# A change to a kernel

A Trainium2 kernel in raw Bass. Each change is traced through the code before it is run; then its result is given, and at the end why.

## The inputs

From the reference program:

~~~python
kernel_name = 'mk_macaron_d2_jaxref_r4_3aaf96'
~~~

The reference program's inputs, by name, type and shape:

~~~text
L0_attn_x: float32 [8, 512, 256]
L0_attn_Wq: float32 [256, 256]
L0_attn_Wk: float32 [256, 256]
L0_attn_Wv: float32 [512, 256]
L0_attn_Wg: float32 [512, 256]
L0_attn_Wgk1: float32 [32, 256]
L0_attn_Wgk2: float32 [256, 32]
L0_attn_bgk2: float32 [256]
L0_attn_Wout: float32 [256, 512]
L0_attn_rms_w: float32 [128]
L0_ffn_w12: float32 [8, 512, 256]
L0_ffn_w3: float32 [8, 256, 256]
L0_ffn_shared_w1: float32 [1024, 256]
L0_ffn_shared_w2: float32 [1024, 256]
L0_ffn_shared_w3: float32 [256, 1024]
L0_ffn_router_w: float32 [8, 256]
L0_ffn_expert_bias: float32 [8]
L1_attn_w_qkv: float32 [768, 256]
L1_attn_b_qkv: float32 [768]
L1_attn_w_out: float32 [256, 256]
L1_attn_b_out: float32 [256]
L1_ffn_W1: float32 [1024, 256]
L1_ffn_b1: float32 [1024]
L1_ffn_W2: float32 [256, 1024]
L1_ffn_b2: float32 [256]
~~~

## The kernel

This version passes the check below. Parts that the changes do not touch are left out, as marked.

~~~python
from contextlib import ExitStack
import concourse.bass as bass
from concourse import mybir
P = 128
D = 256
KT = D // P
NSEQ, SEQ = 8, 512
TPS = SEQ // P
EPS = 1e-5
WS = 64.0
HS = 16.0
NE, HE = 8, 256
HSH = 1024
SU, EU = HSH // P, HE // P
TOPK = 2
REGION = NSEQ * SEQ + P
# ... lines 17 to 22 stand in the diff
RELUS = 4
H, DK, DV = 4, 64, 128
GPAIR = H // 2
# ... lines 26 to 30 left out
QB, KB = 32, 64
NB = SEQ // QB
BPT = P // QB
HG = AH // 4
HALVES = 2
# ... lines 36 to 38 left out
AX = mybir.AxisListType
F32 = mybir.dt.float32
F16 = mybir.dt.float16
I32 = mybir.dt.int32
# ... lines 43 to 46 left out
assert LCH * NSEQ * LPS == sum(LATER.values()) and LCH <= TPS * D
class Space:
# ... lines 49 to 55 stand in the diff
        if n == name:
            return slice(at, at + w)
        at += w
NCONST = sum(CONST_COLS.values())
def ds(at, n):
    return bass.ds(at, n)
def build(nc, T, out):
    ctx = ExitStack()
    with ctx:
        def sb(name, shape, dt=F32):
            return ctx.enter_context(nc.sbuf_tensor(name, shape, dt))
# ... lines 67 to 74 left out
        def const(name):
            return consts[:, const_at(name)]
# ... lines 77 to 86 left out
        later = pair("later", sum(LATER.values()))
# ... lines 88 to 99 left out
        rows = sb("rows", [P, 5 * D + NE])
        bgk_row, b2_row, bo_row = (rows[:, n * D:(n + 1) * D] for n in range(3))
        bv_row = rows[:, 3 * D:5 * D]
        ebias_row = rows[:, 5 * D:]
# ... lines 104 to 112 stand in the diff
        rstd = sb("rstd", [P, TPS])
        tsum, thr = sb("tsum", [P, 2]), sb("thr", [P, 2, 2])
        eps = sb("eps", [P, TPS])
        neghalf = sb("neghalf", [P, 4 * TPS])
# ... lines 117 to 156 left out
        mv_ready, rstd_ready, xn_ready = sem("mv_ready"), sem("rstd_ready"), sem("xn_ready")
# ... lines 158 to 161 left out
        pool_stood = sem("pool_wait_stood_alone")
        stood = sem("wait_stood_alone")
        def names(prefix, text):
            return {n: sem(f"{prefix}_{n}") for n in text.split()}
        S = []
        for n, kind in enumerate(SUBLAYERS):
            text = {
                "ffn0": "router_ready scores_ready gate_step mask_ready pos_ready base_set rows_ready gate_set scattered0 "
# ... lines 170 to 176 stand in the diff
                       "gate_ready gate_done gate_scaled o_ready sq_ready ss_ready orstd_step orstd_ready og_ready ogt_ready "
                       "ogt_hi ogt_lo y_ready y_taken",
# ... lines 179 to 186 left out
        N0 = lambda n: n * NSEQ
        def earlier(n):
            return SUBLAYERS[:n].count("ffn0")
# ... lines 190 to 204 left out
        def ffn0_space():
# ... lines 206 to 218 left out
            m.onehot, m.picked = r([TOPK, TPS * NE]), r([TOPK, TPS * NE])
            m.gate, m.scatter_rows = r([2, TOPK, TPS]), r([2, TOPK, TPS], I32)
# ... lines 221 to 227 stand in the diff
            m.table = r([2 * TILES + NE], I32)
            return m
        def later_stage():
            return yg[:, :, :].rearrange("p t d -> p (t d)")[:, 0:LCH]
        def later_chunks(g):
            if not isinstance(g, int):
                return (2, 3, g * 2 + 2), (SU, SU, g * 2 + 3)
            if g < 2:
                return (1, 2, g * 3), (4, 5, g * 3 + 1), (SU, SU, g * 3 + 2)
# ... lines 237 to 247 stand in the diff
            return isinstance(g, int) and g == 0
        def is_second(g):
            return isinstance(g, int) and g == 1
        def second_last(g):
            return isinstance(g, int) and g == NSEQ - 2
        def after_ffn0(n):
            return n > 0 and SUBLAYERS[n - 1] == "ffn0"
# ... lines 255 to 287 left out
        def win_space():
# ... lines 289 to 296 left out
            m.p = r([TPS, BPT * KT * 2, KB])
            m.pt = r([2, BPT * KT, P])
# ... lines 299 to 307 stand in the diff
            if t >= lag:
                return g, u, t - lag
# ... lines 310 to 312 left out
        def windows(half, hg):
            first = half * (NB // HALVES) * QB
            return bass.AP(values, first * D + hg * P, [[D, KB], [QB * D, NB // HALVES], [1, P]])
        block = ctx.enter_context(nc.Block())
        def each_sequence(eng, body, peel=False):
            with eng.Fori(0, NSEQ // 2 - peel) as i:
                for u in range(2):
                    body(2 * i + u, u)
            if peel:
                for u in range(2):
                    body(NSEQ - 2 + u, u)
# ... lines 324 to 326 left out
        def each_tile(eng, step, depth, done=0):
            first = 8
            for i in range(done, first):
                tile_at(step, i)
            with eng.Fori(first // 4, TILES // 4) as b:
                for u in range(4):
                    step(4 * b + u, b, u, lambda back: True)
            for i in range(TILES // 4 * 4, TILES + depth):
                tile_at(step, i)
        def in_slot(v):
            return 16 * len(range(v, TILES, 4))
# ... lines 338 to 362 left out
        def _(sp):
            sp.dma_start(consts[:], T["consts"]).then_inc(small_loaded, 16)
            xd = T["x"].rearrange("(t p) d -> p t d", p=P)
            sp.dma_start(x[:, 0:TPS, :], xd[:, 0:TPS, :]).then_inc(x_loaded[0], 16)
            sp.dma_start(rows[:], T["rows"]).then_inc(small_loaded, 16)
            sp.dma_start(cols[:], T["cols"]).then_inc(small_loaded, 16)
            for m, (name, n) in enumerate(loads):
                if m >= NST:
                    sp.wait_ge(w_lo_done, m - NST + 1)
                sp.dma_start(stage[:, m % NST, 0:n], T[name]).then_inc(staged[m % NST], 16)
                if m == FIRST + 1:
                    sp.dma_start(x[:, TPS:, :], xd[:, TPS:, :]).then_inc(x_loaded[1], 16)
# ... lines 375 to 381 stand in the diff
                if not earlier(n):
                    staging_left(sp)
                    for c in range(NSEQ * LPS):
                        if c:
                            sp.wait_ge(later_lo_done, c)
                        sp.dma_start(later_stage(), T["w_later"][:, c * LCH:(c + 1) * LCH]).then_inc(later_in, 16)
                sp.wait_ge(s["tab_ready"], 1 + 3 * earlier(n))
                for e in range(NE):
                    row = sp.value_load(m.table[0:1, 2 * TILES + e:2 * TILES + e + 1], min_val=0, max_val=ROWS - P)
                    sp.dma_start(expert_x[ds(row, P), :], m.zeros).then_inc(s["zero_filled"], 16)
                sp.wait_ge(s["zero_filled"], 16 * (DUMP + NE) * (1 + earlier(n)))
                sp.wait_ge(s["tab_ready"], 3 * (1 + earlier(n)))
                for r in range(TOPK):
                    sp.wait_ge(s[f"scattered{r}"], 16 * (NSEQ + G0) * TPS)
                def step(i, b, u, has):
                    if has(0):
                        row = sp.value_load(m.table[0:1, ds(i, 1)], min_val=0, max_val=ROWS - P)
# ... lines 399 to 409 stand in the diff
                for at in (0, PAD + SEQ):
                    sp.dma_start(values.ap()[at:at + PAD, :], m.vz[0][0:PAD, 0].rearrange("p a b -> p (a b)")).then_inc(s["padded"], 16)
                sp.wait_ge(s["padded"], 32)
                def body(g, u):
                    sp.wait_ge(s["v_copied"], (g + 1) * HALVES)
                    if g:
                        for half in range(HALVES):
                            sp.wait_ge(s[f"v_in{half}"], 32 * g)
                    sp.dma_start(values.ap()[PAD:PAD + SEQ, :].rearrange("(t p) d -> p t d", p=P), m.vrow).then_inc(s["v_out"], 16)
                    if g >= 2:
                        sp.wait_ge(s["c_ready"], TPS * (g - 1))
                    sp.wait_ge(s["v_out"], 16 * (g + 1))
                    for half in range(HALVES):
                        for hg in range(2):
                            rows_ = slice(hg * KB, (hg + 1) * KB)
                            blks = slice(half * (NB // HALVES), (half + 1) * (NB // HALVES))
                            sp.dma_start(m.vz[u][rows_, blks, hg],
                                         windows(half, hg)).then_inc(s[f"v_in{half}"], 16)
# ... lines 428 to 441 left out
        def _(pool):
# ... lines 443 to 445 left out
            def rstd_of(m):
                pool.wait_ge(mv_ready, m + 1)
                nc.gpsimd.tensor_tensor(rstd[:], mv[:, :, 1], eps[:], ALU.add).then_inc(rstd_step, 1)
                pool.wait_ge(rstd_step, m + 3)
                nc.gpsimd.tensor_tensor(rstd[:], rstd[:], neghalf[:, 0:TPS], ALU.pow).then_inc(rstd_ready, 1)
            def work_left(n):
                if n:
# ... lines 453 to 512 stand in the diff
                            nc.gpsimd.indirect_dma_start(
                                expert_x[:, :], bass.IndirectOffsetOnAxis(m.scatter_rows[:, u, r, t:t + 1], 0),
                                m.xn[u][:, t, :], None).then_inc(s[f"scattered{r}"], 16)
                    pool.wait_ge(s["scattered1"], 16 * TPS * ((g + G0) + 1))
                def body(g, u):
                    if not second_last(g):
                        rstd_of(g + N0(n) + 2)
                    dispatch(g + 1, 1 - u)
# ... lines 521 to 533 stand in the diff
                    nc.gpsimd.tensor_tensor(m.orstd, m.ss, eps[:, 0:1, None].broadcast_to([P, 2, TPS * H // 2]), ALU.add).then_inc(s["orstd_step"], 1)
                    pool.wait_ge(s["orstd_step"], g + 1)
                    nc.gpsimd.tensor_tensor(m.orstd, m.orstd, neghalf.rearrange("p (a b) -> p a b", a=2), ALU.pow).then_inc(s["orstd_ready"], 1)
                    pool.wait_ge(s["orstd_ready"], g + 1)
                    for j in range(2):
                        pool.wait_ge(s["gate_done"], g * TPS + 2 * j + 2)
# ... lines 540 to 554 stand in the diff
                nc.gpsimd.tensor_tensor(m.hb, bq_col[:, :, None].broadcast_to([P, KT, 2]),
                                        const("heads")[:, None, :].broadcast_to([P, KT, 2]), ALU.mult)
                nc.gpsimd.memset(m.k[:, :, :, 0:PAD], 0.0)
                nc.gpsimd.memset(m.k[:, :, :, PAD + SEQ:], 0.0).then_inc(s["zeroed"], 1)
                def normalize(g, t):
                    pool.wait_ge(s["rl_ready"], g * TPS + t + 1)
                    nc.gpsimd.tensor_tensor(m.p[:, t], m.p[:, t],
                                            m.rl[:, t % 2, :, None].broadcast_to([P, BPT * KT * 2, KB]), ALU.mult).then_inc(s["norm_ready"], 1)
# ... lines 563 to 591 left out
            nc.gpsimd.tensor_scalar(b2_row, b2_row, 0.5, None, ALU.mult).then_inc(ready0, 1)
            nc.gpsimd.tensor_scalar(rms_col, rms_col, WS, None, ALU.mult).then_inc(ready0, 1)
            pool.wait_ge(ready0, 2)
            for w in (xt_hi, xt_lo):
                nc.gpsimd.memset(w[:, :, :, 0:PAD], 0.0)
# ... lines 597 to 604 stand in the diff
            def halves_hi(which):
                for m in which:
# ... lines 607 to 610 left out
            def later_hi(c):
                act.wait_ge(later_in, 16 * (c + 1))
                nc.scalar.activation(later[0][:, ds(c * LCH, LCH)], later_stage(), ACT.Copy, scale=WS).then_inc(later_hi_done, 1)
# ... lines 614 to 616 left out
            def ffn0(n):
                s, m = S[n], ffn0_space()
                G0, T0 = earlier(n) * NSEQ, earlier(n) * TILES
                def body(g, u):
                    def hi(k):
                        act.wait_ge(s["prod_ready"], (g + G0) * SU + k + 3)
                        if k == 0:
                            act.wait_ge(s["y_ready"], (g + G0) * 2 + 2)
                        nc.scalar.activation(m.h_hi[:, k, :], m.prod[:, k % PRODS, :], ACT.Copy).then_inc(s["h_hi_ready"], 1)
                    if is_first(g):
                        scores(0)
                    elif not is_last(g) and not is_second(g):
                        scores(g + 1)
                    for k in range(SU):
                        act.wait_ge(s["up_ready"], (g + G0) * SU + k + 1)
                        act.wait_ge(s["prod_ready"], (g + G0) * SU + k + 1)
                        nc.scalar.activation(m.silu[:, k % 2, :], ps[:, up_bank(g, k), :], ACT.Silu, scale=1 / WS).then_inc(s["silu_ready"], 1)
                        if k >= 1:
                            hi(k - 1)
                        if is_first(g) and k == 6:
                            xt_hi_of(N0(n) + 1, 1)
                        if is_second(g) and k == 1:
                            xt_hi_of(N0(n) + 2, 0)
                        if is_second(g) and k == 4:
                            scores(2)
                        for at, _, c in later_chunks(g):
                            if at == k and not earlier(n):
                                later_hi(c)
                    hi(SU - 1)
                    if is_first(g):
                        scores(1)
                    elif is_last(g):
                        xt_hi_of(N0(n + 1), 0)
                    elif not second_last(g):
                        xt_hi_of(g + N0(n) + 2, u)
                    for at, _, c in later_chunks(g):
                        if at == SU and not earlier(n):
                            later_hi(c)
# ... lines 655 to 703 left out
            def gla(n):
# ... lines 705 to 730 left out
                def body(g, u):
                    act.wait_ge(s["kt_ready"], g + 1)
                    nc.scalar.activation(m.kt.rearrange("p c a k -> p (c a k)"),
                                         ps[:, 4:6, :].rearrange("p a b -> p (a b)")[:, 0:(TPS - 1) * GPAIR * P], ACT.Copy).then_inc(s["kt_copied"], 1)
                    if not is_last(g):
                        low_keys(g + 1)
                        softplus(g + 1)
                    for j in range(2):
                        act.wait_ge(s["o_ready"], g * 2 + j + 1)
                        nc.scalar.activation(flat(m.squares[:, j]), ps[:, 2 * j:2 * j + 2, :].rearrange("p a b -> p (a b)"), ACT.Square,
                                             scale=DV ** -0.5).then_inc(s["sq_ready"], 1)
                    if not is_last(g):
                        queries(g + 1)
                        exps(g + 1)
                    for c in range(TPS):
                        act.wait_ge(s["gate_ready"], g * TPS + c + 1)
                        nc.scalar.activation(m.gate[:, c // 2, :, c % 2].rearrange("p h a d -> p h (a d)"),
                                             ps[:, GGATE[c], :].rearrange("p (h x) -> p h x", h=2), ACT.Silu, scale=1 / WS).then_inc(s["gate_done"], 1)
                    def turned_hi(j):
                        act.wait_ge(s["ogt_ready"], g * 2 + j + 1)
                        nc.scalar.activation(flat(m.o_hi[:, j]), ps[:, 2 * j:2 * j + 2, :].rearrange("p a b -> p (a b)"), ACT.Copy).then_inc(s["ogt_hi"], 1)
                    if not is_last(g):
                        values(g + 1, GV, range(TPS - 1))
                    turned_hi(0)
                    if not is_last(g):
                        xt_hi_of(g + N0(n) + 2, u, GXT)
                        values(g + 1, GV, range(TPS - 1, TPS))
                    turned_hi(1)
# ... lines 759 to 767 left out
            def win(n):
# ... lines 769 to 801 left out
                def step(g, u):
                    for t in range(TPS):
                        if t == 2 and not is_last(g):
                            xt_hi_of(g + N0(n) + 2, u)
                        if has_turn(g, t, 2):
                            g2, _, t2 = turns_back(g, u, t, 2)
# ... lines 808 to 841 left out
        def _(dve):
# ... lines 843 to 881 left out
            def ln_scale(m, at, first=False, into=xn):
# ... lines 883 to 886 left out
                for t in range(TPS):
                    ins = nc.vector.tensor_scalar(into[:, t, 0:D], x[:, ds(at + t, 1), :].rearrange("p a d -> p (a d)"),
                                                  mv[:, t, 0:1], rstd[:, t:t + 1], ALU.subtract, ALU.mult)
                ins.then_inc(xn_ready, 1)
            def xt_lo_of(m, u, b=0):
                dve.wait_ge(xt_hi_ready, m + 1)
# ... lines 893 to 906 stand in the diff
                dve.wait_ge(s["combined"], q + 1 + G0)
                dve.sem_inc(stood, 1)
# ... lines 909 to 912 left out
            def ffn0(n):
                s, m = S[n], ffn0_space()
# ... lines 915 to 921 stand in the diff
                    dve.sem_inc(s["prod_ready"], 2)
                if not earlier(n):
                    dve.sem_inc(s["y_taken"], 2)
                if not earlier(n):
                    dve.sem_inc(s["rows_ready"], 1)
                nc.vector.tensor_scalar(m.base, const("regions"), -1.0, None, ALU.add).then_inc(s["base_set"], 1)
                dve.wait_ge(s["base_set"], 1 + earlier(n))
                def route(g, u):
                    step = [0]
                    def link(ins):
                        step[0] += 1
                        ins.then_inc(s["gate_step"], 1)
                        dve.wait_ge(s["gate_step"], (g + G0) * GSTEPS + step[0])
# ... lines 935 to 960 left out
                    def place():
# ... lines 962 to 964 left out
                        link(nc.vector.tensor_tensor(m.base, m.base, ps[:, 0, 96:96 + NE], ALU.add))
                        link(nc.vector.tensor_tensor(
                            m.picked, m.onehot, m.row.rearrange("p t e -> p (t e)")[:, None, :].broadcast_to([P, TOPK, TPS * NE]), ALU.mult))
# ... lines 968 to 974 stand in the diff
                def body(g, u):
                    compare, choose, pick, place = route(g + 1, 1 - u)
                    def lo(k):
                        dve.wait_ge(s["h_hi_ready"], (g + G0) * SU + k + 1)
                        nc.vector.tensor_tensor(m.h_lo[:, k, :], m.prod[:, k % PRODS, :], m.h_hi[:, k, :],
                                                ALU.subtract).then_inc(s["h_lo_ready"], 1)
                    def take(half):
                        dve.wait_ge(s["y_ready"], (g + G0) * 2 + half + 3)
                        xs = x[:, ds(g * TPS + 2 * half, 2), :]
                        nc.vector.scalar_tensor_tensor(out=xs, in0=ps[:, 6 + half, :].rearrange("p (t d) -> p t d", t=2),
                                                       scalar=0.5 / (WS * HS), in1=xs, op0=ALU.mult,
                                                       op1=ALU.add).then_inc(s["y_taken"], 1)
                    def routing(k):
# ... lines 988 to 1003 left out
                        elif second_last(g):
# ... lines 1005 to 1009 left out
                            elif k == 2:
                                place()
# ... lines 1012 to 1018 stand in the diff
                                (compare, choose, pick)[k]()
                            elif k == 4:
                                place()
                    if is_first(g):
                        first = route(0, 0)
# ... lines 1024 to 1050 left out
                    elif not is_first(g) and not second_last(g):
                        for r in range(TOPK):
                            dve.wait_ge(s[f"scattered{r}"], 16 * TPS * ((g + G0) + 1))
                        ln_scale(g + N0(n) + 2, (g + 2) * TPS, into=m.xn[u])
                    take(0)
                    if is_last(g):
# ... lines 1057 to 1065 stand in the diff
                        place()
                        for r in range(TOPK):
                            dve.wait_ge(s[f"scattered{r}"], 16 * TPS * (G0 + 1))
# ... lines 1069 to 1077 left out
                def tabulate(part):
                    nt = NSEQ * TPS
                    def link(ins):
                        done[0] += 1
                        ins.then_inc(s["tab_step"], 1)
                        dve.wait_ge(s["tab_step"], done[0] + earlier(n) * TAB_STEPS)
                    if part == 0:
                        link(nc.vector.tensor_tensor(m.count, m.base, const("regions"), ALU.subtract))
# ... lines 1086 to 1097 left out
                    if part == 2:
                        link(nc.vector.tensor_reduce(m.sums[:, 0], m.over, AX.X, ALU.add))
                        link(nc.vector.tensor_tensor(m.over, m.over, m.jump[:, None, :].broadcast_to([P, TILES, NE]), ALU.mult))
                    if part == 3:
                        link(nc.vector.tensor_reduce(m.sums[:, 1], m.over, AX.X, ALU.add))
# ... lines 1103 to 1123 stand in the diff
                        j, v = i - 1, (u - 1) % 2
                        dve.wait_ge(s["tile_silu"], j + 1 + T0)
                        if not isinstance(j, int) or j >= 2:
                            dve.wait_ge(s["th_turned"], j - 1 + T0)
                        nc.vector.scalar_tensor_tensor(out=m.t_prod[:, v], in0=ps[:, 2 + v, HE:2 * HE],
                                                       scalar=m.tile_x[:, (u - 1) % 4, D:D + 1], in1=m.t_silu[:, v],
                                                       op0=ALU.mult, op1=ALU.mult).then_inc(s["tile_prod"], 1)
                    if has(2):
                        j, v = i - 2, u % 2
                        dve.wait_ge(s["th_hi"], j + 1 + T0)
# ... lines 1134 to 1141 left out
                                                ALU.mult).then_inc(s["tile_y"], 1)
# ... lines 1143 to 1145 left out
                dve.wait_ge(s["tile_y"], TILES + T0)
# ... lines 1147 to 1181 left out
            def gla(n):
# ... lines 1183 to 1198 left out
                def scaled(g):
                    up, down = (a.rearrange("p a (c t) -> p a c t", t=P) for a in (m.up, m.down))
                    dve.wait_ge(s["exps_ready"], g * 2 + 1)
                    nc.vector.tensor_tensor(m.f, up[:, :, 0:TPS - 1, P - 1], up[:, :, 1:TPS, MID], ALU.mult).then_inc(s["f_step"], 1)
                    dve.wait_ge(s["f_step"], g * 3 + 1)
                    nc.vector.memset(up[:, :, :, MID], 1.0).then_inc(s["f_step"], 1)
                    dve.wait_ge(s["exps_ready"], g * 2 + 2)
                    nc.vector.memset(down[:, :, :, MID], 1.0).then_inc(s["f_step"], 1)
                    dve.wait_ge(s["qk_copied"], (g + 1) * 2 * GPAIR)
                    dve.wait_ge(s["f_step"], g * 3 + 3)
                    nc.vector.tensor_tensor(m.q, m.q, m.up, ALU.mult).then_inc(s["q_ready"], 1)
                    nc.vector.tensor_tensor(m.k, m.k, m.down, ALU.mult).then_inc(s["k_ready"], 1)
                STEPS = 5
                def chain(g):
                    step = [0]
                    def link(ins):
                        step[0] += 1
                        ins.then_inc(s["s_step"], 1)
                        dve.wait_ge(s["s_step"], g * STEPS + step[0])
# ... lines 1218 to 1229 left out
                def body(g, u):
# ... lines 1231 to 1254 left out
                    for j in range(2):
# ... lines 1256 to 1258 left out
                        nc.vector.tensor_tensor(flat(m.o_lo[:, j]), ps[:, 2 * j:2 * j + 2, :].rearrange("p a b -> p (a b)"),
                                                flat(m.o_hi[:, j]), ALU.subtract).then_inc(s["ogt_lo"], 1)
                    for half in range(2):
                        dve.wait_ge(s["y_ready"], g * 2 + half + 1)
                        xs = x[:, ds(g * TPS + 2 * half, 2), :]
                        nc.vector.scalar_tensor_tensor(out=xs, in0=ps[:, GY[half], :].rearrange("p (t d) -> p t d", t=2),
                                                       scalar=1 / WS, in1=xs, op0=ALU.mult, op1=ALU.add).then_inc(s["y_taken"], 1)
                    dve.wait_ge(s["y_taken"], g * 2 + 4)
                    dve.sem_inc(x_updated, 1)
                def second_last_(g):
# ... lines 1269 to 1278 stand in the diff
                s, m = S[n], win_space()
                dve.wait_ge(s["zeroed"], 1)
                sc = ps[:, 2:4, :].rearrange("p a (b k) -> p (a b) k", k=KB)
                def softmax(g, t):
                    dve.wait_ge(s["sc_ready"], g * TPS + t + 1)
                    nc.vector.tensor_reduce(m.mx, sc, AX.X, ALU.max).then_inc(s["mx_ready"], 1)
# ... lines 1285 to 1290 left out
                def sums(g, u, t):
# ... lines 1292 to 1326 left out
                nc.vector.scalar_tensor_tensor(out=m.brow[32:33, :], in0=rows[32:33, 2 * D:4 * D], scalar=WS, in1=m.brow[32:33, :],
                                               op0=ALU.mult, op1=ALU.subtract).then_inc(s["bias_lo"], 1)
                xt_lo_of(N0(n) + 1, 1, WXT)
                dve.wait_ge(xn_ready, N0(n) + 2)
# ... lines 1331 to 1336 left out
                    ct_lo(g, u, t)
                take(NSEQ - 1)
# ... lines 1339 to 1345 stand in the diff
            xt_lo_of(0, 0)
            ternary()
# ... lines 1348 to 1352 left out
        def _(pe):
# ... lines 1354 to 1357 left out
            def both(w, sl):
# ... lines 1359 to 1371 left out
            def ffn0(n):
                s, m = S[n], ffn0_space()
                G0, T0 = earlier(n) * NSEQ, earlier(n) * TILES
# ... lines 1375 to 1397 left out
                def body(g, u):
# ... lines 1399 to 1445 left out
                        pe.wait_ge(s["tile_y"], TILES + T0)
# ... lines 1447 to 1497 left out
                            pe.wait_ge(s["tile_y"], j - 1 + T0)
# ... lines 1499 to 1511 left out
            def l1ffn(n):
                s = S[n]
                h_hi, h_lo, _ = l1ffn_space()
# ... lines 1515 to 1548 left out
            def gla(n):
# ... lines 1550 to 1586 left out
                def body(g, u):
# ... lines 1588 to 1591 left out
                    for c in range(TPS):
                        sl = slice(c * P, (c + 1) * P)
                        for p in range(GPAIR):
                            for h in range(2):
                                rows_ = slice(h * DK, (h + 1) * DK)
# ... lines 1597 to 1615 left out
                    for c in range(TPS - 1):
                        at = c * GPAIR * DV
                        for p in range(GPAIR):
                            for h in range(2):
                                rows_ = slice(h * DK, (h + 1) * DK)
# ... lines 1621 to 1625 left out
                    for c in range(TPS):
# ... lines 1627 to 1630 left out
                        for p in range(GPAIR):
# ... lines 1632 to 1634 left out
                            if c:
                                for h in range(2):
                                    rows_ = slice(h * DK, (h + 1) * DK)
# ... lines 1638 to 1698 left out
            def win(n):
# ... lines 1700 to 1792 left out
                def step(g, u):
                    for t in range(TPS):
# ... lines 1795 to 1797 left out
                        if has_turn(g, t, 2):
                            g2, _, t2 = turns_back(g, u, t, 2)
# ... lines 1800 to 1829 left out
            nc.tensor.matmul(ps[:, 7, 0:2], const("ones"), tsum[:], start=True, stop=True).then_inc(tern_sum, 1)
# ... lines 1831 to 1835 left out
def constants(np):
# ... lines 1837 to 1840 left out
    c = {
# ... lines 1842 to 1846 left out
        "window": np.where((kk >= q) & (kk <= q + 2 * PAD), 0.0, MASKED),
        "heads": p % 32 // AD == np.arange(2)[None, :],
        "rowsel": p % 32 == 0,
# ... lines 1850 to 1855 stand in the diff
    def tiles(w):
        k, n = w.shape
        return np.ascontiguousarray(w.reshape(k // P, P, n).transpose(1, 0, 2).reshape(P, -1))
# ... lines 1859 to 1867 left out
    later = {
        "w_up": tiles(a["L0_ffn_w12"].reshape(-1, D).T),
        "w_dn": tiles(a["L0_ffn_w3"].transpose(0, 2, 1).reshape(-1, D)),
        "g_qk": tiles(np.concatenate([a["L0_attn_Wq"], a["L0_attn_Wk"]]).T),
        "g_v": tiles(a["L0_attn_Wv"].T),
        "g_g": tiles(a["L0_attn_Wg"].reshape(GPAIR, 2, DV, D).transpose(1, 0, 2, 3).reshape(H * DV, D).T),
# ... lines 1874 to 1902 left out
~~~

## The check

Each version is built for the chip and then run in the instruction-level simulator with its race detector on. The run must end, and the outputs must be finite and agree with the reference within bounds. A version can fail by a data race, a semaphore race, a deadlock, NaN or inf, wrong values, a read of memory that it has not written, or a refusal by the build. The simulator fills memory that was never written with NaN and refuses most reads of bytes that still belong to an earlier tile.

## Change 1, to the kernel above

~~~diff
--- before.py
+++ after.py
@@ -17,6 +17,8 @@
 TILES = NSEQ * SEQ * TOPK // P + NE - 1
 DUMP = TILES - NSEQ * SEQ * TOPK // P
 ROWS = NE * REGION + DUMP * P
+TOKENS = NSEQ * SEQ
+RW = D + 2
 FF = 1024
 FU = FF // P
 PRODS = 4
@@ -49,7 +51,8 @@
     pass
 SUBLAYERS = ("ffn0", "gla", "ffn0", "l1ffn", "win", "l1ffn")
 CONST_COLS = {"ident": 128, "ones": 128, "causal": 128, "cumref": 128, "tri": NE * NE,
-              "window": 64, "heads": 2, "heads_ws": 2, "rowsel": 1, "iota": TILES, "regions": NE}
+              "window": 64, "heads": 2, "heads_ws": 2, "rowsel": 1, "iota": TILES, "regions": NE,
+              "home": TOPK * NSEQ * TPS, "nowhere": 1}
 def const_at(name):
     at = 0
     for n, w in CONST_COLS.items():
@@ -104,9 +107,7 @@
         cols = sb("cols", [P, FU + 2 * KT + 1])
         b1_col, bq_col, bk_col = cols[:, 0:FU], cols[:, FU:FU + KT], cols[:, FU + KT:FU + 2 * KT]
         rms_col = cols[:, FU + 2 * KT:]
-        xn = sb("xn", [P, TPS, D + 1])
-        expert_rows = sb("expert_rows", [P, TOPK, (NSEQ + 2) * TPS])
-        gather_rows = sb("gather_rows", [P, 2, TOPK, TPS], I32)
+        xn = sb("xn", [P, TPS, RW])
         yg = sb("yg", [P, TPS, D])
         stats = sb("stats", [P, TPS, 6])
         mv = sb("mv", [P, TPS, 2])
@@ -170,7 +171,7 @@
                         "scattered1 up_ready silu_ready prod_ready h_hi_ready h_lo_ready y_ready y_taken "
                         "zeros_set zero_filled tab_step tab_ready tile_in0 tile_in1 tile_in2 tile_in3 tile_turned "
                         "tile_hi tile_lo tile_up tile_silu tile_prod th_turned th_hi th_lo tile_down tile_y tile_out0 "
-                        "tile_out1 tile_out2 tile_out3 rows_step gathered0 gathered1 combined",
+                        "tile_out1 tile_out2 tile_out3 first_even first_odd both_even both_odd combined",
                 "l1ffn": "up_ready relu_ready h_hi_ready h_lo_ready y_ready y_taken bias_added",
                 "gla": "stacked t_ready t_hi t_lo qk_ready qk_copied logits_ready lb_ready soft_step g_ready v_ready v_copied "
                        "kt_ready kt_copied cum_ready exps_ready f_step q_ready k_ready at_ready masked st_ready s_step "
@@ -221,7 +222,8 @@
             m.base = r([NE])
             m.count, m.tiles, m.end, m.jump = (r([NE]) for _ in range(4))
             m.more = r([NE, NSEQ * TPS])
-            m.tile_x, m.zeros = r([4, D + 1]), r([D + 1])
+            m.tile_x, m.zeros = r([4, RW]), r([RW])
+            m.homes = r([TILES], I32)
             m.xn = (xn, m.tile_x)
             m.over, m.sums = r([TILES, NE]), r([2, TILES])
             m.before = r([NE, NE])
@@ -237,11 +239,17 @@
             if g == NSEQ - 2:
                 return (0, 1, g * 2 + 2), (3, 3, g * 2 + 3)
             return ()
+        def back(n, which, odd):
+            return S[n][f"{which}_{('even', 'odd')[odd]}"]
+        def back_by(n, q, odd):
+            return 8 * (q - odd) + 16 + 8 * NSEQ * earlier(n)
         def yg_buffers(n):
             if "ffn0" in SUBLAYERS[n:]:
                 return [yg[:, :, :]]
             at = Carve(wup[0])
             return [at([TPS, D]), at([TPS, D])]
+        def routed_rows(q, r):
+            return routed[r * TOKENS + q * SEQ:r * TOKENS + (q + 1) * SEQ, :].rearrange("(t p) d -> p t d", p=P)
         def is_last(g):
             return isinstance(g, int) and g == NSEQ - 1
         def is_first(g):
@@ -299,9 +307,8 @@
             m.c_hi, m.c_lo = r([2, KT, SEQ], F16), r([2, KT, SEQ], F16)
             m.mx, m.sum, m.rl = r([BPT * KT * 2]), r([2, BPT * KT * 2]), r([2, BPT * KT * 2])
             return m
-        STORE_LAG = 6
-        expert_x = nc.dram_tensor("expert_x", (ROWS, D + 1), F32, kind="Internal").ap()
-        expert_y = nc.dram_tensor("expert_y", (TILES * P, D), F32, kind="Internal").ap()
+        expert_x = nc.dram_tensor("expert_x", (ROWS, RW), F32, kind="Internal").ap()
+        routed = nc.dram_tensor("routed", (TOPK * TOKENS + P, D), F32, kind="Internal").ap()
         values = nc.dram_tensor("values", (SEQ + 2 * PAD, D), F32, kind="Internal")
         WXT = 4
         def turns_back(g, u, t, lag):
@@ -375,7 +382,7 @@
             def ffn0(n):
                 s, m = S[n], ffn0_space()
                 G0, T0 = earlier(n) * NSEQ, earlier(n) * TILES
-                sp.wait_ge(s["zeros_set"], 1 + earlier(n))
+                sp.wait_ge(s["zeros_set"], 2 + 2 * earlier(n))
                 for d in range(DUMP):
                     at = NE * REGION + d * P
                     sp.dma_start(expert_x[at:at + P, :], m.zeros).then_inc(s["zero_filled"], 16)
@@ -399,11 +406,14 @@
                         if not isinstance(i, int) or i >= 4:
                             sp.wait_ge(s["tile_prod"], i - 3 + T0)
                         sp.dma_start(m.tile_x[:, u, :], expert_x[ds(row, P), :]).then_inc(s[f"tile_in{u}"], 16)
-                    if has(STORE_LAG):
-                        j, v = i - STORE_LAG, (u - STORE_LAG) % 4
-                        sp.wait_ge(s["tile_y"], j + 1 + T0)
-                        sp.dma_start(expert_y[ds(j * P, P), :], m.t_y[:, v, :]).then_inc(s[f"tile_out{v}"], 16)
-                each_tile(sp, step, STORE_LAG)
+                each_tile(sp, step, 0)
+                for v in range(4):
+                    sp.wait_ge(s[f"tile_out{v}"], in_slot(v) * (1 + earlier(n)))
+                buffers = yg_buffers(n + 1)
+                for q in range(NSEQ):
+                    if q >= len(buffers):
+                        sp.wait_ge(s["combined"], q + 1 - len(buffers) + G0)
+                    sp.dma_start(buffers[q % len(buffers)], routed_rows(q, 0)).then_inc(back(n, "first", q % 2), 16)
             def win(n):
                 s, m = S[n], win_space()
                 sp.wait_ge(s["zeroed"], 2)
@@ -453,60 +463,37 @@
                     pool.wait_ge(x_updated, N0(n))
                 else:
                     staging_left(pool)
-            def gather_first(n, q, u, buffers):
-                s, G0 = S[n], earlier(n) * NSEQ
-                pool.wait_ge(s["rows_step"], q + 1 + G0)
-                if not isinstance(q, int) or q >= len(buffers):
-                    pool.wait_ge(s["combined"], q + 1 - len(buffers) + G0)
-                gather_one(n, q, u, buffers, 0)
-            def gather_second(n, q, u, buffers):
-                s, G0 = S[n], earlier(n) * NSEQ
-                pool.wait_ge(s["gathered0"], 16 * TPS * (q + 1 + G0))
-                if not isinstance(q, int) or q + G0 > 0:
-                    pool.wait_ge(s["gathered1"], 16 * TPS * (q + G0))
-                gather_one(n, q, u, buffers, 1)
-            def gather_one(n, q, u, buffers, r):
-                pool.sem_inc(pool_stood, 1)
-                for t in range(TPS):
-                    nc.gpsimd.indirect_dma_start(
-                        buffers[u % len(buffers)][:, t, :], None, expert_y[:, :],
-                        bass.IndirectOffsetOnAxis(gather_rows[:, u, r, t:t + 1], 0),
-                        compute_op=ALU.add if r else ALU.bypass).then_inc(S[n][f"gathered{r}"], 16)
-            def gathers(n):
-                for v in range(4):
-                    pool.wait_ge(S[n - 1][f"tile_out{v}"], in_slot(v) * (1 + earlier(n - 1)))
-                for stage_ in (gather_first, gather_second):
-                    stage_(n - 1, 0, 0, yg_buffers(n))
-                rstd_of(N0(n))
-                for stage_ in (gather_first, gather_second):
-                    stage_(n - 1, 1, 1, yg_buffers(n))
-            def more_gathers(n, g, u, stage_):
-                if after_ffn0(n) and not (isinstance(g, int) and g >= NSEQ - 2):
-                    stage_(n - 1, g + 2, u, yg_buffers(n))
+            def second_rows(n, q):
+                buffers = yg_buffers(n + 1)
+                pool.wait_ge(back(n, "first", q % 2), back_by(n, q, q % 2))
+                pool.dma_start(buffers[q % len(buffers)], routed_rows(q, 1),
+                               accum_op=ALU.add).then_inc(back(n, "both", q % 2), 16)
             def l1ffn(n):
                 s = S[n]
-                def body(g, u):
-                    more_gathers(n, g, u, gather_first)
+                for g in range(NSEQ):
                     rstd_of(g + N0(n) + 1)
-                    pool.wait_ge(xn_ready, g + N0(n) + 1)
-                    for t in range(TPS):
-                        ins = nc.gpsimd.tensor_tensor(x[:, ds(g * TPS + t, 1), :], x[:, ds(g * TPS + t, 1), :],
-                                                      b2_row[:, None, :], ALU.add)
+                    if after_ffn0(n) and g + 2 < NSEQ:
+                        second_rows(n - 1, g + 2)
+                    pool.wait_ge(xn_ready, g + N0(n) + 2)
+                    for t in range(g * TPS, (g + 1) * TPS):
+                        ins = nc.gpsimd.tensor_tensor(x[:, t:t + 1, :], x[:, t:t + 1, :], b2_row[:, None, :], ALU.add)
                     ins.then_inc(s["bias_added"], 1)
-                    more_gathers(n, g, u, gather_second)
-                each_sequence(pool, body, after_ffn0(n))
             def ffn0(n):
                 s, m = S[n], ffn0_space()
                 G0, T0 = earlier(n) * NSEQ, earlier(n) * TILES
                 work_left(n)
                 nc.gpsimd.memset(m.zeros, 0.0).then_inc(s["zeros_set"], 1)
+                pool.wait_ge(s["zeros_set"], 1 + 2 * earlier(n))
+                nc.gpsimd.tensor_tensor(m.zeros[:, D + 1:RW], const("nowhere"), const("ones")[:, 0:1], ALU.mult).then_inc(s["zeros_set"], 1)
                 def dispatch(g, u):
                     pool.wait_ge(xn_ready, g + N0(n) + 1)
                     pool.wait_ge(s["rows_ready"], (g + G0) + 2)
                     for r in range(TOPK):
                         if r:
                             pool.wait_ge(s["scattered0"], 16 * TPS * ((g + G0) + 1))
-                        nc.gpsimd.tensor_tensor(m.xn[u][:, :, D], m.gate[:, u, r], const("ones")[:, 0:TPS], ALU.mult).then_inc(s["gate_set"], 1)
+                        nc.gpsimd.tensor_tensor(m.xn[u][:, :, D], m.gate[:, u, r], const("ones")[:, 0:TPS], ALU.mult)
+                        nc.gpsimd.tensor_tensor(m.xn[u][:, :, D + 1], const("home")[:, ds(g * TPS + r * NSEQ * TPS, TPS)],
+                                                const("ones")[:, 0:TPS], ALU.mult).then_inc(s["gate_set"], 1)
                         pool.wait_ge(s["gate_set"], (g + G0) * TOPK + r + 1)
                         pool.sem_inc(pool_stood, 1)
                         for t in range(TPS):
@@ -521,13 +508,18 @@
                 rstd_of(N0(n) + 1)
                 dispatch(0, 0)
                 sequences_before_tiles(pool, body)
+                for i in range(TILES):
+                    pool.wait_ge(s["tile_y"], i + 1 + T0)
+                    nc.gpsimd.indirect_dma_start(
+                        routed[:, :], bass.IndirectOffsetOnAxis(m.homes[:, i:i + 1], 0), m.t_y[:, i % 4, :],
+                        None).then_inc(s[f"tile_out{i % 4}"], 16)
+                second_rows(n, 0)
+                rstd_of(N0(n + 1))
+                second_rows(n, 1)
             def gla(n):
                 s, m = S[n], gla_space()
                 work_left(n)
-                def gather(q, u):
-                    gather_first(n - 1, q, u, yg_buffers(n))
-                    gather_second(n - 1, q, u, yg_buffers(n))
-                def body(g, u):
+                def body(g):
                     if not is_last(g):
                         rstd_of(g + N0(n) + 2)
                     pool.wait_ge(s["ss_ready"], g * 2 + 2)
@@ -540,15 +532,12 @@
                         own = flat(m.gate[:, j]).rearrange("p (a d) -> p a d", d=DV)
                         nc.gpsimd.tensor_tensor(own, own, m.orstd[:, j, :, None].broadcast_to([P, TPS * H // 2, DV]),
                                                 ALU.mult).then_inc(s["gate_scaled"], 1)
-                    if not isinstance(g, int) or g + 3 < NSEQ:
-                        gather(g + 3, 1 - u)
+                    if g + 3 < NSEQ:
+                        second_rows(n - 1, g + 3)
                 rstd_of(N0(n) + 1)
-                gather(2, 0)
-                with pool.Fori(0, NSEQ // 2 - 2) as i:
-                    for u in range(2):
-                        body(2 * i + u, u)
-                for g in range(NSEQ - 4, NSEQ):
-                    body(g, g % 2)
+                second_rows(n - 1, 2)
+                for g in range(NSEQ):
+                    body(g)
             def win(n):
                 s, m = S[n], win_space()
                 work_left(n)
@@ -597,8 +586,6 @@
                 nc.gpsimd.memset(w[:, :, :, PAD + SEQ:], 0.0).then_inc(ready0, 1)
             rstd_of(0)
             for n, kind in enumerate(SUBLAYERS):
-                if after_ffn0(n):
-                    gathers(n)
                 {"ffn0": ffn0, "l1ffn": l1ffn, "gla": gla, "win": win}[kind](n)
         @block.scalar
         def _(act):
@@ -893,14 +880,9 @@
                 nc.vector.tensor_tensor(xt_lo[:, u, :, TOK], ps[:, b:b + KT, :], xt_hi[:, u, :, TOK], ALU.subtract).then_inc(xt_lo_ready, 1)
             def next_at(g):
                 return ((g + 1) % NSEQ) * TPS
-            def integer_rows(n, q, u):
-                nc.vector.tensor_scalar(gather_rows[:, u], expert_rows[:, :, ds(q * TPS, TPS)], 0.0, None,
-                                        ALU.add).then_inc(S[n]["rows_step"], 1)
             def combine(n, q, u):
                 s, G0 = S[n], earlier(n) * NSEQ
-                dve.wait_ge(s["gathered0"], 16 * TPS * (q + 1 + G0))
-                dve.wait_ge(s["gathered1"], 16 * TPS * (q + 1 + G0))
-                integer_rows(n, q + 2, u)
+                dve.wait_ge(back(n, "both", u), back_by(n, q, u))
                 b = yg_buffers(n + 1)
                 xs = x[:, ds(q * TPS, TPS), :]
                 nc.vector.tensor_tensor(xs, xs, b[u % len(b)], ALU.add).then_inc(s["combined"], 1)
@@ -915,7 +897,7 @@
                 G0, T0 = earlier(n) * NSEQ, earlier(n) * TILES
                 tri = const("tri").rearrange("p (e j) -> p e j", e=NE)
                 iota = const("iota")
-                GSTEPS, TAB_STEPS = 13, 20
+                GSTEPS, TAB_STEPS = 13, 11
                 if not earlier(n):
                     dve.sem_inc(s["h_lo_ready"], PRODS)
                 if not earlier(n):
@@ -968,7 +950,6 @@
                         link(nc.vector.tensor_reduce(m.rank.rearrange("p t e -> p (t e)")[:, 0:TOPK * TPS],
                                                      m.picked.rearrange("p r (t e) -> p (r t) e", e=NE), AX.X, ALU.add))
                         rows_ = m.rank.rearrange("p t e -> p (t e)")[:, 0:TOPK * TPS].rearrange("p (r t) -> p r t", r=TOPK)
-                        nc.vector.tensor_scalar(expert_rows[:, :, ds(g * TPS, TPS)], rows_, 0.0, None, ALU.add)
                         link(nc.vector.tensor_scalar(m.scatter_rows[:, u], rows_, 0.0, None, ALU.add))
                         dve.sem_inc(s["rows_ready"], 1)
                     return compare, choose, pick, place
@@ -1012,7 +993,7 @@
                             elif k == 3:
                                 tabulate(0)
                                 tabulate(1)
-                            else:
+                            elif k < 6:
                                 tabulate(k - 2)
                         elif not is_last(g):
                             if k < 3:
@@ -1057,9 +1038,6 @@
                         ln_scale(N0(n + 1), 0)
                         xt_lo_of(N0(n + 1), 0)
                     elif second_last(g):
-                        dve.wait_ge(s["gate_step"], (NSEQ + G0) * GSTEPS)
-                        for q in range(2):
-                            integer_rows(n, q, q)
                         for i in range(HEAD - 1):
                             tile_at(step, i)
                     elif is_first(g):
@@ -1103,21 +1081,12 @@
                         nc.vector.tensor_scalar(m.table[:, TILES:2 * TILES], m.sums[:, 0], NE - 1.0, 2.0 * HE, ALU.min,
                                                 ALU.mult).then_inc(s["tab_ready"], 1)
                         dve.wait_ge(s["tab_ready"], 2 + 3 * earlier(n))
-                        link(nc.vector.tensor_scalar(m.count, const("regions"), float(REGION), None, ALU.add))
                         nc.vector.scalar_tensor_tensor(out=m.table[:, 0:TILES], in0=iota, scalar=float(P), in1=m.sums[:, 1],
                                                        op0=ALU.mult, op1=ALU.add).then_inc(s["tab_ready"], 1)
-                    for r in range(TOPK):
-                        if part == 4 + r:
-                            beyond = m.over[:, 0:nt]
-                            link(nc.vector.tensor_tensor(beyond, expert_rows[:, r, 0:nt, None].broadcast_to([P, nt, NE]),
-                                                         m.count[:, None, :].broadcast_to([P, nt, NE]), ALU.is_ge))
-                            link(nc.vector.tensor_tensor(beyond, beyond, m.jump[:, None, :].broadcast_to([P, nt, NE]), ALU.mult))
-                            link(nc.vector.tensor_reduce(m.sums[:, 0, 0:nt], beyond, AX.X, ALU.add))
-                            link(nc.vector.tensor_tensor(expert_rows[:, r, 0:nt], expert_rows[:, r, 0:nt], m.sums[:, 0, 0:nt],
-                                                         ALU.subtract))
                 def step(i, b, u, has):
                     if has(0):
                         dve.wait_ge(s["tile_hi"], i + 1 + T0)
+                        nc.vector.tensor_scalar(m.homes[:, ds(i, 1)], m.tile_x[:, u, D + 1:RW], 0.0, None, ALU.add)
                         nc.vector.tensor_tensor(m.t_lo[:, u % 2], ps[:, u % 2, 0:KT * P].rearrange("p (k t) -> p k t", k=KT),
                                                 m.t_hi[:, u % 2], ALU.subtract).then_inc(s["tile_lo"], 1)
                     if has(1):
@@ -1269,10 +1238,10 @@
                     return isinstance(g, int) and g == NSEQ - 2
                 logits(0)
                 decay(0)
-                scaled(0)
                 combine(n - 1, 1, 1)
                 ln_stats(N0(n) + 1, TPS)
                 ln_scale(N0(n) + 1, TPS)
+                scaled(0)
                 xt_lo_of(N0(n) + 1, 1, GXT)
                 each_sequence(dve, body, True)
             def win(n):
@@ -1339,7 +1308,6 @@
             dve.wait_ge(small_loaded, 48)
             dve.wait_ge(ready0, 4)
             dve.wait_ge(x_loaded[0], 16)
-            nc.vector.memset(expert_rows[:, :, NSEQ * TPS:], 0.0)
             ln_stats(0, 0)
             ln_scale(0, 0, first=True)
             halves_lo(range(FIRST))
@@ -1850,6 +1818,8 @@
         "heads_ws": (p % 32 // AD == np.arange(2)[None, :]) / WS,
         "iota": np.broadcast_to(np.arange(TILES)[None], (P, TILES)),
         "regions": np.broadcast_to(np.arange(NE)[None] * REGION, (P, NE)),
+        "home": np.arange(TOPK * NSEQ * TPS)[None] * P + p,
+        "nowhere": TOPK * TOKENS + p,
     }
     return np.concatenate([np.asarray(c[n], np.float32) for n in CONST_COLS], 1)
 def laid_out(np, a):
~~~

### Trace

1. The hunks in order.
 - Constants: `TOKENS`=4096 and `RW`=258; table columns `home` (64) and `nowhere` (1).
 - Storage: `xn` widens, `expert_rows` and `gather_rows` go, semaphores `first_*` and `both_*` replace `rows_step` and `gathered*`; `tile_x` and `zeros` widen, `homes` [71] int32 arrives.
 - Helpers `back`, `back_by`, `routed_rows`; DRAM `expert_y` becomes `routed` of 8320 rows.
 - SP: the `zeros_set` count, no tile stores, a loop of plain loads into the yg buffers.
 - Pool: `second_rows` accumulates; `l1ffn` and `gla` unroll; `ffn0` sets the home column and scatters tiles.
 - DVE: `combine` waits on `both_*`, `TAB_STEPS` 11, `k < 6`, `homes` written in `step`, `scaled(0)` moved.

2. Do the indices name the right rows? Column c = r*32 + g*4 + t of `home` holds c*128+p = r*4096 + token. `routed_rows(q, r)` starts at r*4096 + q*512 and splits as "(t p)", so row t*128+p lands at partition p, slot t. They match. The largest index is 8192+127 = 8319, the last row of `routed`. These integers are exact in fp32.

3. Is every column of an `expert_x` row written before its scatter? `ln_scale` writes 0:D. Pool writes D, then D+1, whose instruction carries `gate_set`. Each Q7 core takes its queue in order and works on its own partitions, so all eight cores finishing the second write have finished the first. `wait_ge(s["gate_set"], ...)` stands before the DMA. For r=1, `scattered0` covers the reads of the old column.

4. Zero rows: `memset` gives `zeros_set` 1, Pool waits 1, then writes `nowhere` and raises it to 2; SP waits 2. Second use: Pool waits 3 and SP waits 4, out of a total of 4. The fill is complete in both.

5. `homes`: DVE waits `tile_hi` i+1, which follows the load and turn of tile i, and copies column D+1 into column i, converting to int32. For i=0, 9 and 70 the Pool waits `tile_y` i+1, raised three steps later on DVE. `ln_scale` relies in the same way on an increment on its last instruction only, over a strict FIFO queue. Reload of slot u waits `tile_prod` i-3; `tile_prod` for a tile comes one step after its `homes` copy. Both directions are ordered.

6. Tile scatter counts: slots 0 to 2 get 18 DMAs each, slot 3 gets 17, so 288, 288, 288, 272. `in_slot(v)` gives these, doubled in the second use. The DVE wait that guards `t_y` is in left-out lines; it uses semaphores still incremented 16 per tile in the same slot order. Pool reaches its tile loop after the last dispatch, and that dispatch depends on no tile, so no cycle appears.

7. Do two scatters write the same DRAM row? Real homes are unique. Filler rows carry 8192+p', distinct inside one DMA since one tile takes filler from one 128-row block. Different tiles can share them: the `DUMP` tiles all name 8192..8319, and tiles 69 and 70 have only `tile_y` waits between their issues. DMAs through the same queue are not ordered, by the Trainium skill's DMA page. On the chip this is an unordered pair of writes. Nothing reads these rows: `routed_rows` ends at 8191, and the filler values are discarded. Whether the race check compares the runtime row lists of two indirect writes on one queue is not visible; the passing dispatch keeps four unordered indirect writes to `expert_x` in flight, so it at least does not charge the whole tensor. This remains a risk.

8. Load and accumulate: SP waits all four `tile_out` before q=0. `first_even` reaches 16, 32, 48, 64 for q=0, 2, 4, 6; `back_by` gives 8*q+16, the same. Odd q gives 8*(q-1)+16, that is 16 up to 64. The second use adds 64. For one increment to be in flight per parity, q+2 must not start before q is consumed: with one buffer SP waits `combined` q, with two buffers q-1. So `first` of q+2 waits for the combine of q, which waited both DMAs of q. No wait can be met by another DMA's increments.

9. The accumulate reads and later writes its destination with nothing holding the bytes. It is issued from Pool, as the Trainium skill requires for accumulation, after the full `first` count; DVE waits the full `both` count. The next load waits `combined`. Nothing else touches the buffer meanwhile.

10. `yg` also stages `w_later`. Its last chunk is taken at g=6, before the last tiles of DVE and ACT, and SP reloads only after all `tile_out`.

11. Cycle check for gla: second(1) waits first(1), which waits combined 1, from combine(0), which waits both(0), already issued. Pool then issues `rstd_of(N0(n)+1)` before second(2). DVE runs combine(1), stats and scale of sequence 1, then `scaled(0)`. Nothing in Pool's part of that chain needs `q_ready`. In the middle, g=3, second(6) waits combined 6, from combine(5), whose accumulate was issued at g=2. At g=4 second(7) is the last.

12. `l1ffn` after `ffn0`: at g=0, second(2) waits combined 1; at g=5, second(7) waits combined 6. The bias wait moves to `xn_ready` g+N0+2. At g=7 this asks for the next sublayer's first xn, 49 in the last sublayer. Pool already waits `mv_ready` 49 through `rstd_of`, so the statistics exist; the matching `ln_scale` and its place before the take are in left-out lines. No printed line contradicts it.

13. Step counts: tabulation loses 1 + 2*4 = 9 links, 20-9 = 11. The dispatch write removed from `place` was not a link, so 13 stays. With `k < 6`, parts 2 and 3 run at k=4 and 5; `tab_ready` still rises by 3.

14. Space: removed 320+64 bytes, added 16+260 in named tensors, net down 108. `homes`, `tile_x` and `zeros` add 284+16+4 = 304 in the carve, whose size is left out. One more semaphore per ffn0 set is small.

15. Weighing: counts, indices and buffer reuse close. The riskiest new access is the scatter into `routed`; its live rows are closed by SP's `tile_out` waits, while its filler rows are unordered yet unread. The later `xn_ready` wait is second. The forecast is that the version passes, with a data race on the filler rows as the main alternative.

Verdict before the run: it passes the check (chance of passing: 64 in 100).

### Result

The version failed with a data race.

~~~text
RaceCondition: Single-core race (core 0)
WRITE(routed) without proper synchronization with prior op WRITE(routed) that updates ffn00_tile_out3 to 112, but this WRITE only waited on ffn00_tile_out3 >= 96. Both are SDMA packets (numbered per (queue, engine) ring, over the whole run, in the order their producers registered them): prior is packet #91 on SWDGE queue 0 (qPoolDynamic) engine 9; current is packet #94 on SWDGE queue 0 (qPoolDynamic) engine 1: different SDMA engines of one queue, and nothing but a waited semaphore orders packets across engines. Remedy: wait the earlier DMA's semaphore before issuing the later one, or keep ever [cut]
Prior Instruction I-1442 :  PL DMACopy out=[dt.float32@routed_set:[[256, 8320], [1, 256]]] in=[dt.float32@work_set+6912:[[11072, 128], [1, 256]], dt.int32@work_set+9597:[[11072, 128], [1, 1]], R[Pool_last_index_1440]] queue=qPoolDynamic mode=Copy oob_is_err=True cce_op=AluOpType.bypass single_packet=False ant_dge_precooked=False  update:S[ffn00_tile_out3]+=16
Current Instruction I-1454 :  PL DMACopy out=[dt.float32@routed_set:[[256, 8320], [1, 256]]] in=[dt.float32@work_set+6656:[[11072, 128], [1, 256]], dt.int32@work_set+9600:[[11072, 128], [1, 1]], R[Pool_last_index_1452]] queue=qPoolDynamic mode=Copy oob_is_err=True cce_op=AluOpType.bypass single_packet=False ant_dge_precooked=False  update:S[ffn00_tile_out2]+=16
~~~

## Why change 1 failed

Another version passed the same check. Against the failing version (the hunks that bear on the fault; one other is left out):

~~~diff
--- before.py
+++ after.py
@@ -52,7 +52,7 @@
 SUBLAYERS = ("ffn0", "gla", "ffn0", "l1ffn", "win", "l1ffn")
 CONST_COLS = {"ident": 128, "ones": 128, "causal": 128, "cumref": 128, "tri": NE * NE,
               "window": 64, "heads": 2, "heads_ws": 2, "rowsel": 1, "iota": TILES, "regions": NE,
-              "home": TOPK * NSEQ * TPS, "nowhere": 1}
+              "home": TOPK * NSEQ * TPS, "nowhere": NE + DUMP}
 def const_at(name):
     at = 0
     for n, w in CONST_COLS.items():
@@ -308,7 +308,7 @@
             m.mx, m.sum, m.rl = r([BPT * KT * 2]), r([2, BPT * KT * 2]), r([2, BPT * KT * 2])
             return m
         expert_x = nc.dram_tensor("expert_x", (ROWS, RW), F32, kind="Internal").ap()
-        routed = nc.dram_tensor("routed", (TOPK * TOKENS + P, D), F32, kind="Internal").ap()
+        routed = nc.dram_tensor("routed", (TOPK * TOKENS + (NE + DUMP) * P, D), F32, kind="Internal").ap()
         values = nc.dram_tensor("values", (SEQ + 2 * PAD, D), F32, kind="Internal")
         WXT = 4
         def turns_back(g, u, t, lag):
@@ -382,10 +382,11 @@
             def ffn0(n):
                 s, m = S[n], ffn0_space()
                 G0, T0 = earlier(n) * NSEQ, earlier(n) * TILES
-                sp.wait_ge(s["zeros_set"], 2 + 2 * earlier(n))
+                sp.wait_ge(s["zeros_set"], 1 + earlier(n))
                 for d in range(DUMP):
                     at = NE * REGION + d * P
-                    sp.dma_start(expert_x[at:at + P, :], m.zeros).then_inc(s["zero_filled"], 16)
+                    sp.dma_start(expert_x[at:at + P, 0:D + 1], m.zeros).then_inc(s["zero_filled"], 16)
+                    sp.dma_start(expert_x[at:at + P, D + 1:RW], const("nowhere")[:, NE + d:NE + d + 1], allow_slow_non_contiguous=True).then_inc(s["zero_filled"], 16)
                 if not earlier(n):
                     staging_left(sp)
                     for c in range(NSEQ * LPS):
@@ -395,8 +396,9 @@
                 sp.wait_ge(s["tab_ready"], 1 + 3 * earlier(n))
                 for e in range(NE):
                     row = sp.value_load(m.table[0:1, 2 * TILES + e:2 * TILES + e + 1], min_val=0, max_val=ROWS - P)
-                    sp.dma_start(expert_x[ds(row, P), :], m.zeros).then_inc(s["zero_filled"], 16)
-                sp.wait_ge(s["zero_filled"], 16 * (DUMP + NE) * (1 + earlier(n)))
+                    sp.dma_start(expert_x[ds(row, P), 0:D + 1], m.zeros).then_inc(s["zero_filled"], 16)
+                    sp.dma_start(expert_x[ds(row, P), D + 1:RW], const("nowhere")[:, e:e + 1], allow_slow_non_contiguous=True).then_inc(s["zero_filled"], 16)
+                sp.wait_ge(s["zero_filled"], 32 * (DUMP + NE) * (1 + earlier(n)))
                 sp.wait_ge(s["tab_ready"], 3 * (1 + earlier(n)))
                 for r in range(TOPK):
                     sp.wait_ge(s[f"scattered{r}"], 16 * (NSEQ + G0) * TPS)
@@ -483,8 +485,6 @@
                 G0, T0 = earlier(n) * NSEQ, earlier(n) * TILES
                 work_left(n)
                 nc.gpsimd.memset(m.zeros, 0.0).then_inc(s["zeros_set"], 1)
-                pool.wait_ge(s["zeros_set"], 1 + 2 * earlier(n))
-                nc.gpsimd.tensor_tensor(m.zeros[:, D + 1:RW], const("nowhere"), const("ones")[:, 0:1], ALU.mult).then_inc(s["zeros_set"], 1)
                 def dispatch(g, u):
                     pool.wait_ge(xn_ready, g + N0(n) + 1)
                     pool.wait_ge(s["rows_ready"], (g + G0) + 2)
@@ -1819,7 +1819,7 @@
         "iota": np.broadcast_to(np.arange(TILES)[None], (P, TILES)),
         "regions": np.broadcast_to(np.arange(NE)[None] * REGION, (P, NE)),
         "home": np.arange(TOPK * NSEQ * TPS)[None] * P + p,
-        "nowhere": TOPK * TOKENS + p,
+        "nowhere": TOPK * TOKENS + np.arange(NE + DUMP)[None] * P + p,
     }
     return np.concatenate([np.asarray(c[n], np.float32) for n in CONST_COLS], 1)
 def laid_out(np, a):
~~~

Every filler row of `expert_x` carried the same home set, `"nowhere": TOPK * TOKENS + p`. It was written through `m.zeros[:, D + 1:RW]`, and SP copied that one block behind each expert's rows and into every `DUMP` block. Two tiles with filler could therefore scatter to the same rows from 8192 to 8319.

The message fits tiles 27 and 30. Slot 3's seventh scatter raises `tile_out3` to 7*16 = 112 and is tile 27. The `homes` offsets differ by 3 (9597, 9600), and tile 30 uses slot 2. The Pool loop waits only `tile_y` between issues. The wait for `tile_out3` >= 96 covers slot 3 through tile 23. The packets run on engines 9 and 1, which only a completion semaphore orders, as the DMA skill page and the message both say. That both tiles are partly filled ends of experts is likely; the message names no row.

The repair gives each expert and each dump block its own 128 homes, `(NE + DUMP) * P` = 1920 rows, and fills the home column block by block. Concurrent scatters become disjoint, a cure without a new wait.

The overlap is real on a chip, but `routed_rows` ends at row 8191. The colliding bytes are never read, so only the checker objects.

The trace in hindsight. Step 7 went wrong. It found that "Different tiles can share them" and that only `tile_y` stands between issues, then left the verdict open because "Nothing reads these rows". A race check compares accesses, and two unordered writes suffice. The inference from the passing dispatch, whose scatters go to distinct `expert_x` rows, pointed the other way: a check that accepts those but works by rows must object when rows coincide.

The step also looked mainly at tiles 69 and 70. The 128 filler rows SP places at each `m.table[0:1, 2 * TILES + e:...]` carried the same homes, so experts' partly filled tiles could collide much earlier, which the printed fill loop shows. Step 15 then ranked an overlap already established below a pass. The slot counts in step 6 and the byte counts in step 14 hold on recount.

To carry over. When indirect scatters send filler rows to a shared dump area, check that scatters which may be in flight together never name the same dump row. The race check counts two unordered writes even where nobody reads the bytes.
